# A change to a kernel

A Trainium2 kernel in raw Bass. Each change is traced through the code before it is run; then its result is given, and at the end why.

## The inputs

From the reference program:

~~~python
kernel_name = 'mk_cond_seq_d2_seqx_r8_4e9589'
~~~

The reference program's inputs, by name, type and shape:

~~~text
x: float32 [16, 128, 144]
cond_1152: float32 [16, 144]
L0_cond_w_adaln: float32 [144, 864]
L0_cond_b_adaln: float32 [864]
L0_cond_w_qkv: float32 [144, 432]
L0_cond_b_qkv: float32 [432]
L0_cond_w_proj: float32 [144, 144]
L0_cond_b_proj: float32 [144]
L0_cond_w_gate: float32 [144, 4]
L0_cond_w1: float32 [4, 144, 576]
L0_cond_b1: float32 [4, 576]
L0_cond_w2: float32 [4, 576, 144]
L0_cond_b2: float32 [4, 144]
L1_cond_ln1_w: float32 [144]
L1_cond_ln1_b: float32 [144]
L1_cond_wq: float32 [144, 144]
L1_cond_wk: float32 [144, 144]
L1_cond_wv: float32 [144, 144]
L1_cond_wo: float32 [144, 144]
L1_cond_wo_b: float32 [144]
L1_cond_ln2_w: float32 [144]
L1_cond_ln2_b: float32 [144]
L1_cond_fc1_w: float32 [144, 576]
L1_cond_fc1_b: float32 [576]
L1_cond_fc2_w: float32 [576, 144]
L1_cond_fc2_b: float32 [144]
L1_cond_ada_w: float32 [144, 864]
L1_cond_ada_b: float32 [864]
~~~

## The kernel

This version passes the check below. Parts that the changes do not touch are left out, as marked.

~~~python
from contextlib import ExitStack
import concourse.bass as bass
from concourse import mybir
ALU = mybir.AluOpType
ACT = mybir.ActivationFunctionType
AX = mybir.AxisListType
F32 = mybir.dt.float32
F32R = mybir.dt.float32r
BF16 = mybir.dt.bfloat16
P = 128
BATCH, SEQ, C = 16, 128, 144
HEADS, HD = 16, 9
EXPERTS, HID = 4, 576
SCALE = HD ** -0.5
EPS = (1e-6, 1e-5)
CM = P
CR = C - CM
SLOT = 32
NS = P // SLOT
G = 4
NG = BATCH // G
# ... lines 22 to 28 stand in the diff
MROWS = SROWS + 2
CT = HD * HEADS
ROWS8 = 8 * HEADS
VW = 32
MT0 = EXPERTS * HID // P
MT1 = 5
MSET = (0, 1, 3, 4)
def build(nc, x, cond, w_adaln, b_adaln, w_qkv, b_qkv, w_proj, b_proj, w_gate, w1, b1, w2, b2,
          ln1_w, ln1_b, wq, wk, wv, wo, wo_b, ln2_w, ln2_b, fc1_w, fc1_b, fc2_w, fc2_b,
          ada_w, ada_b, out):
    qk_dram = nc.dram_tensor("qk_scratch", [G, 2, PARTS, CT, SEQ], BF16).ap()
    gate_dram = nc.dram_tensor("gate_scratch", [2, 2, BATCH, C], F32).ap()
    with ExitStack() as ctx:
        def sb(name, shape, dt=F32):
            return ctx.enter_context(nc.sbuf_tensor(name, shape, dt))
        def sem(name):
            return ctx.enter_context(nc.semaphore(name))
        bank = [ctx.enter_context(nc.psum_tensor(f"bank{i}", [P, 512], F32)) for i in range(8)]
        S_BANK, ST_BANK, O_BANK, PREP, SMALL = (0, 1), (2, 3), (4, 5), bank[6], bank[7]
        MOD_BANK = (bank[0][:, 0:P], PREP[:, 0:P])
        GATE_BANK = (bank[4][:, 0:2 * C], PREP[:, P:P + 2 * C])
        START_BANK = (PREP, bank[1], bank[2])
# ... lines 51 to 78 left out
        g_att = sb("g_att", [P, G, C])
        g_mlp = sb("g_mlp", [P, G, C])
# ... lines 81 to 119 left out
        QA = sb("QA", [P, G, HEADS, SEQ], BF16)
        KA = sb("KA", [P, G, HEADS, SEQ], BF16)
        V = sb("V", [P, G, HEADS, VW])
        v_last = sb("v_last", [P, C])
        mx = sb("mx", [P, HEADS])
        mp = sb("mp", [P, 2, HEADS], BF16)
        mT = sb("mT", [2 * HEADS, SEQ], BF16)
# ... lines 127 to 130 left out
        aT = sb("aT", [P, SEQ])
        aTr = sb("aTr", [CR + 1, SEQ])
# ... lines 133 to 135 left out
        lmax = sb("lmax", [P, G])
        beat = sb("beat", [P, EXPERTS, G, EXPERTS])
        cnt = sb("cnt", [P, G, EXPERTS])
        sel = sb("sel", [P, G, EXPERTS])
        dl = sb("dl", [P, G, EXPERTS])
        ex = sb("ex", [P, G, EXPERTS])
        es = sb("es", [P, G, EXPERTS])
        den = sb("den", [P, G])
        rden = sb("rden", [P, G])
        cw = sb("cw", [P, G, EXPERTS])
        bw2 = sb("bw2", [P, 2, C])
        bias2 = sb("bias2", [P, 2, C])
        acc = sb("acc", [P, C])
        names = """ld_x0 ld_x ld_c ld_ada0 ld_ada1 ld_ln ld_qkv0 ld_qkv1 ld_wo ld_w1 ld_f1 ld_w2
            zeroed pooled silu cond_T cond_c mod_mm mod_done gate_c gate_st wsplit qk_weights split_s
            stats_s sums_s vars_s aggr_s rstd_s normed T_done h_main h_hi h_rest r_hi h_ready
            qk_mm part_a part_r part_b part_c scr_w v_mm v_ready v3_ready
            s_mm max_s msplit mt_mm mt_c m_ld st_mm exp_s pv_mm o_ev o_T rinv_s an_s a_T a_c
            proj_mm att_t x_att g_att_ld g_mlp_ld gate_x cw_b mix_s mod_read
            gl_mm gl_c lg_T gate_s gate_e cw_s b2_s w1_mm gelu w2_mm acc_s acc_g x_mlp
            f1_mm f1_gelu f2_mm f2_t st_out""".split()
        s = {n: sem(n) for n in names}
        qk_ld = [sem(f"qk_ld{j}") for j in range(G)]
        def need(eng, name, value):
            if isinstance(value, int) and value <= 0:
                return
            eng.wait_ge(s[name], value)
        def xt(t):
            return xs[:, bass.ds(t * C, C)] if not isinstance(t, int) else xs[:, t * C:(t + 1) * C]
        def col(tile, ph, t):
            return tile[:, ph, t:t + 1] if isinstance(t, int) else tile[:, ph, bass.ds(t, 1)]
        def following(ph, g):
            if isinstance(g, int) and g == NG - 1:
                return (ph + 1, 0) if ph < 3 else None
            return ph, g + 1
        def attention_order(first, last, mod_too=False):
            tail = mlp_prefix(last)
            for pos in range(0 if first else -AHEAD, QUADS * (G + 1) if last else QUADS * G - AHEAD):
                k, q = pos // QUADS, pos % QUADS
                own = k < G
                if pos + LEAD < QUADS * G or (own and not last):
# ... lines 177 to 184 stand in the diff
                    yield "LOAD", (0, 2)
                if pos - 1 < QUADS * G and not (first and pos == 0):
                    yield "PV", pos - 1
                if q == 2 and (k + 1 < G or (own and not last)):
                    yield "MAX_T", k + 1
                if not (first and k < 1) and q > 0:
# ... lines 191 to 216 stand in the diff
        def mlp_prefix(last):
            if not last:
                return None
            return [[("MLP", s_) for s_ in part] for part in
                    (OVERLAP[0:2], OVERLAP[2:3], OVERLAP[3:4], OVERLAP[4:])]
        OVERLAP = [("GATE_LOAD", 0), ("UP", 0), ("UP", 1), ("UP", 2), ("UP", 3), ("NORM", 1), ("NORM_APPLY", 1)]
        def attention_start(L):
            if L == 0:
                for t in range(3):
                    yield "QK", t
                    yield "QK_PARTS", t
                for j in range(G):
                    yield "LOAD", (0, j)
                yield "V", (0, 0)
                yield "V", (0, 1)
            yield "NORM", 1
            yield "NORM_APPLY", 1
            for p in range(LEAD):
                yield "MAX", p
                if p == 2:
                    yield "H_MAIN", 1
                if p == 4:
                    yield "H_REST", 1
# ... lines 240 to 246 stand in the diff
                if not (last and L == 1):
                    yield "NORM", 1
                    yield "NORM_APPLY", 1
            tiles = MT0 if L == 0 else MT1
            for m in range(tiles):
                if L == 0 and m == 4:
                    yield "LOGITS", 0
                if not (first and m < 4):
                    yield "UP", m
                if L == 0 and m == 6:
                    yield "LOGITS_T", 0
                if L == 0 and m == 10:
                    yield "MIX", 0
            if L == 1:
                between = {0: [("H_MAIN", 1)], 1: [("H_REST", 1)], 2: [("H_SPLIT", 1)]}
            else:
                between = {1: [("H_MAIN", 1)], 2: [("H_REST", 1)], 3: [("H_SPLIT", 1)]}
            if last:
                between = {-1: [("H_MAIN", 1)], 0: [("H_REST", 1)], 1: [("H_SPLIT", 1)],
                           2: [("START", ("QK", 0))],
                           3: [("START", ("QK_PARTS", 0)), ("START", ("QK", 1))],
                           4: [("START", ("QK_PARTS", 1)), ("START", ("QK", 2))],
                           5: [("START", ("QK_PARTS", 2)), ("START", ("V", (0, 0)))]
                           + [("START", ("LOAD", (0, j))) for j in range(G)],
                           6: [("START", ("V", (0, 1)))]} if L == 0 else {}
# ... lines 272 to 275 left out
        def phases(eng, setup, attention, mlp):
# ... lines 277 to 285 left out
            for L in range(2):
                for what, i in attention_start(L):
                    attention(what, i, L, 0, True)
                group(attention_order(True, False, mod_too=L == 0), attention, L, 0)
                with eng.Fori(1, NG - 1) as g:
                    group(attention_order(False, False), attention, L, g)
                group(attention_order(False, True), attention, L, NG - 1)
                group(mlp_order(L, True, False), mlp, L, 0)
                with eng.Fori(1, NG - 1) as g:
                    group(mlp_order(L, False, False), mlp, L, g)
                group(mlp_order(L, False, True), mlp, L, NG - 1)
        def after(ph, g):
            return (ph + 1, 0) if isinstance(g, int) and g == NG - 1 else (ph, g + 1)
        def inputs_used(eng, ph, g):
            if isinstance(g, int) and g == 0:
                ph, g = ph - 1, NG
            if ph in (0, 2):
                need(eng, "v_mm", 2 * (NG * (ph // 2) + g))
# ... lines 304 to 314 left out
        def _(sp):
# ... lines 316 to 319 left out
            def load_ada(L, w, b):
                done = s[f"ld_ada{L}"]
                sp.dma_start(ada_m[L], w[0:CM, :]).then_inc(done, 16)
                sp.dma_start(ada_r[L][0:CR, :], w[CM:C, :]).then_inc(done, 16)
                sp.dma_start(ada_r[L][CR:CR + 1, :], b.unsqueeze(0)).then_inc(done, 16)
# ... lines 325 to 344 left out
            def load_late(step):
# ... lines 346 to 366 left out
                if step == 3:
# ... lines 368 to 377 left out
                    sp.dma_start(b2_sb[:, :, :], b2.partition_broadcast(P)).then_inc(s["ld_w2"], 16)
# ... lines 379 to 383 left out
            def wait_loads(a):
                if not isinstance(a, int) or a > 0:
                    sp.wait_ge(qk_ld[G - 1], QK_LOADS * a)
            def store_parts(a, t):
# ... lines 388 to 390 left out
                for which, lo, n, row in (((t - 1, 0, ROWS8, 0),) if t > 0 else
                                          ((0, 0, HEADS, ROWS8), (1, HEADS, HEADS, ROWS8))):
                    for p in range(PARTS):
                        sp.dma_start(qk_dram[:, which, p, row:row + n, :].rearrange("j c t -> c j t"),
                                     parts[lo:lo + n, t, p, :].rearrange("c (j t) -> c j t", j=G)
                                     ).then_inc(s["scr_w"], 16)
            def load_qk(a, j):
                slot_free = 16 * a - 16 + 4 * j + 4
                if not isinstance(a, int):
                    slot_free = sp.snap(slot_free)
                need(sp, "st_mm", slot_free)
                if j == 0:
                    need(sp, "scr_w", 192 * (a + 1))
                sp.dma_start(QA[0:SROWS, j, :, :].rearrange("p h t -> p (h t)"),
                             qk_dram[j, 0].rearrange("s (d h) t -> (s d) (h t)", h=HEADS)
                             .partition_broadcast(PARTS)).then_inc(qk_ld[j], 16)
                for p in range(PARTS):
                    r = p * PARTS * HD
# ... lines 409 to 419 stand in the diff
                             gates[:, L, :].rearrange("b (w c) -> b w c", w=2)).then_inc(s["gate_st"], 16)
                need(sp, "gate_st", 16 * (L + 1))
# ... lines 422 to 430 stand in the diff
                    if i == MOD_STEPS - 1:
                        store_gates(1)
                if L == 0 and what == "H_REST" and isinstance(g, int) and g == NG - 1:
                    load_late(3)
                nxt = a if start else a + 1
                if what == "QK_PARTS":
                    store_parts(nxt, i)
                if what == "LOAD":
                    load_qk(a + i[0], i[1])
# ... lines 440 to 446 stand in the diff
                    ov = out.rearrange("b p c -> p b c")
                    dst = ov[:, t:t + G, :] if isinstance(g, int) else ov[:, bass.ds(t, G), :]
                    src = xs[:, t * C:(t + G) * C] if isinstance(g, int) \
                        else xs[:, bass.ds(t * C, G * C)]
                    sp.dma_start(dst, src.rearrange("p (b c) -> p b c", c=C)).then_inc(s["st_out"], 16)
            phases(sp, lambda: None, attention, mlp)
            sp.wait_ge(s["st_out"], 16 * NG)
        @block.gpsimd
        def _(pool):
            gp = nc.gpsimd
            gp.memset(ident[:, :], 0.0)
            gp.memset(identb[:, :], 0.0)
            gp.memset(xr[:, :, :, :], 0.0)
            gp.memset(minus_half[:, :], -0.5)
            gp.memset(lnr[:, 0:1], 1.0)
# ... lines 462 to 469 left out
            gp.memset(V[:, :, :, :], 0.0).then_inc(s["pooled"], 1)
            pool.wait_ge(s["pooled"], 3)
            gp.memset(V[:, :, :, HD:HD + 1], 1.0)
# ... lines 473 to 479 left out
            def split(n, hi, lo, rest, src, srcr):
                gp.tensor_tensor(lo[:, :], src, hi[:, :].bitcast(F32),
# ... lines 482 to 487 left out
                                     ALU.subtract).then_inc(s["split_s"], 1)
                    pool.wait_ge(s["split_s"], 3 * n + 2 + i)
            def inverse_deviation(ph, g):
                n = NG * ph + g
                need(pool, "aggr_s", n + 1)
                gp.tensor_tensor(rstd[:, :], var_eps[:, :], minus_half[:, :],
                                 ALU.pow).then_inc(s["rstd_s"], 1)
            def part_c(a, t):
                n = rows(t)
                need(pool, "part_b", 3 * a + t + 1)
                gp.tensor_tensor(parts[0:n, t, 2, :], resid[0:n, :], parts[0:n, t, 1, :],
                                 ALU.subtract).then_inc(s["part_c"], 1)
            def attention(what, i, L, g, start=False):
                a = NG * L + g
                if what == "NORM":
# ... lines 503 to 509 stand in the diff
                    else:
                        split(1, wg_hi, wg_lo, wg_r, sg[:, :], sgr[:, :])
                        split(2, f1_hi, f1_lo, f1_r, sf, sfr)
            def mlp(what, i, L, g):
                if what == "NORM":
                    inverse_deviation(*after(2 * L + 1, g))
                if what != "MIX":
                    return
                if isinstance(g, int) and g == 0:
                    pool.wait_ge(s["ld_w2"], NW2)
                for j in range(G):
                    t = G * g + j
                    if j == 0:
                        need(pool, "cw_s", g + 1)
                    wcol = cw[:, j, :].unsqueeze(2).to_broadcast([P, EXPERTS, C])
# ... lines 525 to 541 left out
        def _(act):
            sc = nc.scalar
            def h_main(ph, g):
                n = NG * ph + g
                inputs_used(act, ph, g)
                if isinstance(n, int) and n == 0:
                    act.wait_ge(s["mod_read"], 1)
                need(act, "T_done", 2 * n + 1)
                for j in range(G):
                    t = G * g + j
                    last = sc.activation(h32[:, j * SEQ:(j + 1) * SEQ], PREP[:, j * SEQ:(j + 1) * SEQ],
                                         ACT.Identity, bias=col(b_main, ph, t), scale=col(a_main, ph, t))
                last.then_inc(s["h_main"], 1)
            def h_round(ph, g, rest):
                n = NG * ph + g
                if rest:
                    need(act, "h_rest", n + 1)
                    sc.copy(hR[:, :], r32[:, :]).then_inc(s["r_hi"], 1)
                else:
                    need(act, "h_main", n + 1)
                    sc.copy(hhi[:, :], h32[:, :]).then_inc(s["h_hi"], 1)
            def part_a(a, t, src):
                n = rows(t)
                if t == 0:
                    need(act, "scr_w", 192 * a)
                need(act, "qk_mm", 3 * a + t + 1)
                sc.copy(parts[0:n, t, 0, :], src[0:n, :]).then_inc(s["part_a"], 1)
            def part_b(a, t):
                n = rows(t)
                need(act, "part_r", 3 * a + t + 1)
                sc.copy(parts[0:n, t, 1, :], resid[0:n, :]).then_inc(s["part_b"], 1)
            def v_out(a, k):
                need(act, "v_mm", 2 * a + k + 1)
                if isinstance(a, int) and a == 0 and k == 0:
                    act.wait_ge(s["pooled"], 4)
                if k == 0:
                    need(act, "pv_mm", 16 * (a - 1) + 12)
                    sc.copy(V[:, 0:G - 1, :, 0:HD].rearrange("p j h d -> p (j h) d"),
                            PREP[:, 0:(G - 1) * C].rearrange("p (h d) -> p h d", d=HD)
# ... lines 581 to 587 stand in the diff
                sc.copy(V[:, G - 1, :, 0:HD],
                        v_last[:, :].rearrange("p (h d) -> p h d", d=HD)).then_inc(s["v3_ready"], 1)
            def m_out(B):
                need(act, "mt_mm", B + 1)
                need(act, "m_ld", 16 * B)
                sc.copy(mT[:, :], SMALL[0:2 * HEADS, 0:SEQ // 2].bitcast(BF16)).then_inc(s["mt_c"], 1)
            def m_store(B, j):
                need(act, "mt_c", B + 1)
                act.dma_start(QA[SROWS:MROWS, j, :, :], mT[:, :]).then_inc(s["m_ld"], 16)
            def exp_quad(qi, q):
                need(act, "st_mm", qi + 1)
                need(act, "pv_mm", qi - 1)
                sc.activation(pr[:, q % 2, :], bank[ST_BANK[q % 2]][:, :], ACT.Exp,
                              scale=SCALE).then_inc(s["exp_s"], 1)
            def o_out(B, j):
                need(act, "pv_mm", 4 * B + 4)
                need(act, "o_T", B)
                sc.copy(osb[:, :], bank[O_BANK[j % 2]][:, :]).then_inc(s["o_ev"], 1)
            def a_out(B, o_bank):
                need(act, "a_T", B + 1)
                need(act, "proj_mm", B)
                sc.copy(aT[:, :], o_bank[:, 0:SEQ])
                sc.copy(aTr[:, :], o_bank[0:CR + 1, SEQ:2 * SEQ]).then_inc(s["a_c"], 1)
            def gates_out(L):
                act.wait_ge(s["mod_mm"], 3 * L + 3)
                if L == 1:
                    act.wait_ge(s["mod_read"], 2)
                for w in range(2):
                    sc.copy(gates[:, L, w * C:(w + 1) * C],
                            GATE_BANK[L][0:BATCH, w * C:(w + 1) * C]).then_inc(s["gate_c"], 1)
            def setup():
                act.wait_ge(s["ld_c"], 16)
                sc.activation(c_tmp[:, C:2 * C], c_nat[:, 0:C], ACT.Exp, scale=-1.0).then_inc(s["silu"], 1)
                act.wait_ge(s["cond_T"], 1)
                sc.copy(cT[:, :], SMALL[:, 0:BATCH])
                sc.copy(cTr[:, :], SMALL[0:CR + 1, BATCH:2 * BATCH]).then_inc(s["cond_c"], 1)
            def attention(what, i, L, g, start=False):
                a = NG * L + g
# ... lines 626 to 636 left out
                if what == "V":
                    v_out(a + i[0], i[1])
                if what == "V3":
                    v_take(a)
                if what == "H_MAIN":
                    h_main(*after(2 * L, g))
                if what in ("H_REST", "H_SPLIT"):
                    h_round(*after(2 * L, g), what == "H_SPLIT")
                if what == "QK":
                    part_a(nxt, i, START_BANK[i] if start else PREP)
                if what == "QK_PARTS":
                    part_b(nxt, i)
                if what == "MOD" and i == MOD_STEPS - 1:
                    gates_out(1)
                if L == 0 and isinstance(g, int) and g == NG - 1:
                    if what == "NORM":
                        act.wait_ge(s["ld_w1"], 16 * (2 + 3 * NS))
# ... lines 654 to 660 stand in the diff
                            last = sc.copy(dst, src)
                        last.then_inc(s["wsplit"], 1)
            def mlp(what, i, L, g):
                if what == "LOGITS":
                    need(act, "gl_mm", g + 1)
                    need(act, "lg_T", g)
                    sc.copy(lgT[:, :], SMALL[0:EXPERTS, :]).then_inc(s["gl_c"], 1)
                if what == "UP" and L == 0:
                    if i == 0 and isinstance(g, int) and g == 0:
                        act.wait_ge(s["split_s"], 9)
                    if i == 0:
                        need(act, "w2_mm", 8 * g)
                    need(act, "w1_mm", MT0 * g + i + 1)
                    sc.activation(hid[:, i * GT:(i + 1) * GT], bank[i % 4][:, :],
                                  ACT.Gelu_apprx_tanh).then_inc(s["gelu"], 1)
                if what == "UP" and L == 1:
                    if i == 0:
                        need(act, "w2_mm", 8 * NG)
# ... lines 679 to 681 left out
                    dst = hid[:, i * GT:(i + 1) * GT] if i < 4 else hid4[0:n, :]
                    sc.activation(dst, bank[i % 4][0:n, :], ACT.Gelu).then_inc(s["f1_gelu"], 1)
                if what == "MIX":
                    need(act, "gate_e", g + 1)
                    sc.activation(ex[:, :, :], dl[:, :, :], ACT.Exp).then_inc(s["gate_x"], 1)
                if what == "H_MAIN":
                    h_main(*after(2 * L + 1, g))
                if what in ("H_REST", "H_SPLIT"):
                    h_round(*after(2 * L + 1, g), what == "H_SPLIT")
# ... lines 691 to 698 left out
        def _(dve):
            v = nc.vector
            done = [0]
            def step(ins):
                done[0] += 1
                ins.then_inc(s["mod_done"], 1)
                dve.wait_ge(s["mod_done"], done[0])
            def weights(L):
                dve.wait_ge(s["ld_qkv%d" % L], NQKV[L])
                for src, dst in ((sq[L], wp32), (sqr[L], wr32)):
                    sv = src[:, 0:2 * C].rearrange("p (w h d) -> p w d h", w=2, d=HD)
                    for w in range(2):
                        v.tensor_copy(dst[:, w * ROWS8:(w + 1) * ROWS8].rearrange("p (d h) -> p d h", d=8),
                                      sv[:, w, 0:8, :])
                    last = v.tensor_copy(dst[:, 2 * ROWS8:2 * C].rearrange("p (w h) -> p w h", w=2),
# ... lines 714 to 727 left out
            def modulation(L):
# ... lines 729 to 746 left out
                v.tensor_copy(c_tmp[:, 0:1], c_tmp[:, C:C + 1]).then_inc(s["mod_read"], 1)
            def norm(ph, g):
                n = NG * ph + g
                if ph == 0:
                    if isinstance(g, int) and g == 0:
# ... lines 752 to 754 left out
                elif ph == 2:
                    need(dve, "x_mlp", G * g + G)
                else:
                    need(dve, "x_att", BATCH * (ph // 2) + G * g + G)
# ... lines 759 to 774 left out
            def norm_apply(ph, g):
                n = NG * ph + g
                need(dve, "rstd_s", n + 1)
                need(dve, "T_done", 2 * n)
                if isinstance(n, int) and n == 0:
# ... lines 780 to 788 left out
            def h_rest(ph, g):
                n = NG * ph + g
                need(dve, "T_done", 2 * n + 2)
                inputs_used(dve, ph, g)
                for j in range(G):
                    t = G * g + j
                    last = v.tensor_scalar(r32[:, j * SEQ:(j + 1) * SEQ], PREP[:, j * SEQ:(j + 1) * SEQ],
                                           col(a_rest, ph, t), col(b_rest, ph, t), ALU.mult, ALU.add)
                last.then_inc(s["h_rest"], 1)
            def h_split(ph, g):
                n = NG * ph + g
# ... lines 800 to 802 left out
                half = slice(2 * SLOT, P)
                v.tensor_tensor(hR[half, :], r32[half, :], hR[half, :].bitcast(F32),
                                ALU.subtract).then_inc(s["h_ready"], 1)
            def part_r(a, t, src):
# ... lines 807 to 809 left out
                v.tensor_tensor(resid[0:n, :], src[0:n, :], parts[0:n, t, 0, :],
                                ALU.subtract).then_inc(s["part_r"], 1)
            def row_max(B, q):
# ... lines 813 to 815 left out
                v.tensor_reduce(mx[:, HQ * q:HQ * (q + 1)],
                                bank[S_BANK[q % 2]][:, :].rearrange("p (h k) -> p h k", k=SEQ),
                                AX.X, ALU.max).then_inc(s["max_s"], 1)
            def max_split(B):
                need(dve, "max_s", 4 * B + 4)
                need(dve, "mt_mm", B)
                v.tensor_copy(mp[:, 0, :], mx[:, :]).then_inc(s["msplit"], 1)
                need(dve, "msplit", 2 * B + 1)
                v.tensor_tensor(mp[:, 1, :], mx[:, :], mp[:, 0, :], ALU.subtract).then_inc(s["msplit"], 1)
                need(dve, "msplit", 2 * B + 2)
            def normalise(B, o_bank):
                need(dve, "o_T", B + 1)
                ov = o_bank[:, :].rearrange("p (h w) -> p h w", w=VW)
                v.reciprocal(rinv[:, :], ov[:, :, HD]).then_inc(s["rinv_s"], 1)
                need(dve, "rinv_s", B + 1)
                need(dve, "a_T", B)
                v.tensor_tensor(an[:, 0:C].rearrange("p (h d) -> p h d", d=HD), ov[:, :, 0:HD],
                                rinv[:, :].unsqueeze(2).to_broadcast([P, HEADS, HD]),
                                ALU.mult).then_inc(s["an_s"], 1)
# ... lines 835 to 842 stand in the diff
            def gating(g):
                n = 4 * g
                need(dve, "lg_T", g + 1)
                need(dve, "cw_b", g)
                v.tensor_copy(lg[:, :, :].rearrange("p j e -> p (j e)"),
                              SMALL[:, 0:G * EXPERTS]).then_inc(s["gate_s"], 1)
                need(dve, "gate_s", n + 1)
                v.tensor_reduce(lmax[:, :], lg[:, :, :], AX.X, ALU.max)
                for e in range(EXPERTS):
                    for lo, hi, op in ((0, e, ALU.is_gt), (e + 1, EXPERTS, ALU.is_ge)):
                        if lo < hi:
                            last = v.tensor_tensor(beat[:, e, :, lo:hi],
                                                   lg[:, :, e:e + 1].to_broadcast([P, G, hi - lo]),
                                                   lg[:, :, lo:hi], op)
                last.then_inc(s["gate_s"], 1)
                need(dve, "gate_s", n + 2)
# ... lines 859 to 861 left out
                v.tensor_reduce(cnt[:, :, :], beat[:, :, :, :].rearrange("p b j e -> p j e b"),
                                AX.X, ALU.add).then_inc(s["gate_s"], 1)
                need(dve, "gate_s", n + 3)
                v.tensor_scalar(sel[:, :, :], cnt[:, :, :], 1.5, None, ALU.is_lt).then_inc(s["gate_s"], 1)
                need(dve, "gate_s", n + 4)
            def mixing(g):
                need(dve, "gate_x", g + 1)
                v.tensor_tensor(es[:, :, :], ex[:, :, :], sel[:, :, :], ALU.mult).then_inc(s["cw_b"], 1)
                need(dve, "cw_b", g + 1)
                v.tensor_reduce(den[:, :], es[:, :, :], AX.X, ALU.add).then_inc(s["mix_s"], 1)
                need(dve, "mix_s", 2 * g + 1)
                v.reciprocal(rden[:, :], den[:, :]).then_inc(s["mix_s"], 1)
                need(dve, "mix_s", 2 * g + 2)
# ... lines 875 to 878 left out
            def experts_residual(g, j, pair):
                t = G * g + j
                if j == 0 and pair == 0:
                    need(dve, "cw_s", g + 1)
                    need(dve, "g_mlp_ld", 16 * (g + 1))
                if pair == 0:
                    need(dve, "b2_s", 3 * t + 3)
                for e in (2 * pair, 2 * pair + 1):
# ... lines 887 to 889 left out
                    src = bank[O_BANK[e // 2]][:, (e % 2) * C:(e % 2 + 1) * C]
                    v.scalar_tensor_tensor(acc[:, :], src, cw[:, j, e:e + 1],
# ... lines 892 to 896 left out
                v.tensor_tensor(tmp[:, :], acc[:, :], g_mlp[:, j, :], ALU.mult).then_inc(s["acc_g"], 1)
                need(dve, "acc_g", t + 1)
                v.tensor_tensor(xt(t), xt(t), tmp[:, :], ALU.add).then_inc(s["x_mlp"], 1)
            def mlp_residual(g, j):
                t = G * g + j
                if j == 0:
                    need(dve, "g_mlp_ld", 16 * (NG + g + 1))
                need(dve, *(("x_att", 2 * BATCH) if isinstance(t, int) and t == 0
                            else ("x_mlp", BATCH + t)))
                need(dve, "f2_mm", t + 1)
                v.tensor_tensor(tmp[:, :], bank[O_BANK[j % 2]][:, 0:C], g_mlp[:, j, :],
                                ALU.mult).then_inc(s["f2_t"], 1)
                need(dve, "f2_t", t + 1)
                v.tensor_tensor(xt(t), xt(t), tmp[:, :], ALU.add).then_inc(s["x_mlp"], 1)
# ... lines 911 to 930 left out
            def attention(what, i, L, g, start=False):
                a = NG * L + g
                B = G * a
                if what == "NORM":
# ... lines 935 to 937 left out
                if what == "H_REST":
                    h_rest(*after(2 * L, g))
                if what == "H_SPLIT":
                    h_split(*after(2 * L, g))
                if what == "QK":
                    part_r(a if start else a + 1, i, START_BANK[i] if start else PREP)
# ... lines 944 to 947 left out
                if what == "MOD" and i == MOD_STEPS - 1:
                    modulation(1)
                if L == 0 and what == "H_SPLIT" and isinstance(g, int) and g == NG - 1:
# ... lines 951 to 955 left out
            def mlp(what, i, L, g):
                if what == "NORM":
# ... lines 958 to 960 left out
                if what == "H_REST":
                    h_rest(*after(2 * L + 1, g))
                if what == "H_SPLIT":
# ... lines 964 to 975 left out
        def _(pe):
            te = nc.tensor
            def transposes(ph, g, rest):
                n = NG * ph + g
# ... lines 980 to 984 left out
                for j in range(G):
                    src = xr[:, j, :, :].rearrange("p s c -> p (s c)") if rest else xn[:, j, :]
                    last = te.transpose(PREP[:, j * SEQ:(j + 1) * SEQ], src, ident[:, :])
                last.then_inc(s["T_done"], 1)
            def product(dst, hi, lo, rest, cols):
                te.matmul(dst, lo[:, cols], hhi[:, :], start=True, stop=False)
                te.matmul(dst, hi[:, cols], hlo[:, :], start=False, stop=False)
                te.matmul(dst, rest[:, cols], hR[:, :], start=False, stop=False)
                return te.matmul(dst, hi[:, cols], hhi[:, :], start=False, stop=True)
            def qk(ph, g, a, L, t, dst):
                if t == 0:
                    need(pe, "h_ready", NG * ph + g + 1)
                    need(pe, "qk_weights", L + 1)
                if dst is PREP:
                    need(pe, "part_r", 3 * a + t)
                cols = slice((t - 1) * ROWS8, t * ROWS8) if t > 0 else slice(2 * ROWS8, 2 * C)
                product(dst[0:rows(t), :], wqk_hi[L], wqk_lo[L], wqk_r[L], cols).then_inc(s["qk_mm"], 1)
            def values(a, L, k):
# ... lines 1003 to 1011 stand in the diff
            def scores(a, B, j, q):
                qi = 4 * B + q
                need(pe, "max_s", qi - 1)
                if q == 0:
                    pe.wait_ge(qk_ld[j], QK_LOADS * (a + 1))
                for i in range(HQ):
                    h = HQ * q + i
                    last = te.matmul(bank[S_BANK[q % 2]][:, i * SEQ:(i + 1) * SEQ],
                                     QA[0:SROWS, j, h, :], KA[0:SROWS, j, h, :], start=True, stop=True)
                last.then_inc(s["s_mm"], 1)
            def scores_T(B, j, q):
                need(pe, "exp_s", 4 * B + q - 1)
                if q == 0:
                    need(pe, "m_ld", 16 * (B + 1))
                for i in range(HQ):
                    h = HQ * q + i
                    last = te.matmul(bank[ST_BANK[q % 2]][:, i * SEQ:(i + 1) * SEQ],
                                     KA[0:MROWS, j, h, :], QA[0:MROWS, j, h, :], start=True, stop=True)
                last.then_inc(s["st_mm"], 1)
            def weigh(a, B, j, q):
                need(pe, "exp_s", 4 * B + q + 1)
                if q == 0:
                    need(pe, "att_t", B - 1)
                    need(pe, *(("v3_ready", a + 1) if j == G - 1 else ("v_ready", 2 * a + 1)))
                for i in range(HQ):
                    last = te.matmul(bank[O_BANK[j % 2]][SLOT * i:SLOT * (i + 1), q * SEQ:(q + 1) * SEQ],
                                     V[:, j, HQ * q + i, :], pr[:, q % 2, i * SEQ:(i + 1) * SEQ],
                                     start=True, stop=True)
                last.then_inc(s["pv_mm"], 1)
            def out_T(B, o_bank):
                need(pe, "o_ev", B + 1)
                for q in range(QUADS):
                    last = te.transpose(o_bank[:, q * SEQ:(q + 1) * SEQ], osb[:, q * SEQ:(q + 1) * SEQ],
                                        ident[:, :])
                last.then_inc(s["o_T"], 1)
            def max_T(B):
                need(pe, "msplit", 2 * B + 2)
                need(pe, "mt_c", B)
                te.transpose(SMALL[0:2 * HEADS, 0:SEQ // 2].bitcast(BF16),
                             mp[:, :, :].rearrange("p s h -> p (s h)"), identb[:, :]).then_inc(s["mt_mm"], 1)
            def att_T(B, o_bank):
                need(pe, "an_s", B + 1)
                te.transpose(o_bank[:, 0:SEQ], an[:, 0:CM], ident[:, :])
                te.transpose(o_bank[0:CR + 1, SEQ:2 * SEQ], an[:, CM:C + 1], ident[:, :]).then_inc(s["a_T"], 1)
            def project(L, B, o_bank):
                need(pe, "a_c", B + 1)
                te.matmul(o_bank[:, 0:C], aTr[:, :], wo_r[L][:, :], start=True, stop=False)
                te.matmul(o_bank[:, 0:C], aT[:, :], wo_m[L][:, :], start=False,
                          stop=True).then_inc(s["proj_mm"], 1)
            def modulation(L, steps):
                pe.wait_ge(s[f"ld_ada{L}"], NADA)
                bk = MOD_BANK[L]
                def modulate(dst, lo, n):
                    te.matmul(dst, ada_m[L][:, lo:lo + n], cT[:, :], start=True, stop=False)
                    return te.matmul(dst, ada_r[L][:, lo:lo + n], cTr[:, :], start=False, stop=True)
                for i in steps:
# ... lines 1068 to 1076 left out
                    for w, k in enumerate((2, 5)):
                        dst = GATE_BANK[L][0:BATCH, w * C:(w + 1) * C]
                        te.matmul(dst, cT[:, :], ada_m[L][:, k * C:(k + 1) * C], start=True, stop=False)
                        te.matmul(dst, cTr[:, :], ada_r[L][:, k * C:(k + 1) * C], start=False,
                                  stop=True).then_inc(s["mod_mm"], 1)
            def setup():
                pe.wait_ge(s["pooled"], 2)
                pe.wait_ge(s["silu"], 2)
                te.transpose(SMALL[:, 0:BATCH], c_nat[:, 0:CM], ident[0:BATCH, 0:BATCH])
                te.transpose(SMALL[0:CR + 1, BATCH:2 * BATCH], c_nat[:, CM:C + 1],
                             ident[0:BATCH, 0:BATCH]).then_inc(s["cond_T"], 1)
                pe.wait_ge(s["cond_c"], 1)
                modulation(0, range(4))
                transposes(0, 0, False)
                transposes(0, 0, True)
                modulation(0, (4,))
# ... lines 1093 to 1101 stand in the diff
                    if what == "PV" and i == 0:
                        need(pe, "gate_c", 2)
# ... lines 1104 to 1110 stand in the diff
                if what == "QK":
                    if start:
                        qk(2 * L, g, a, L, i, START_BANK[i])
                    else:
                        qk(2 * L, g + 1, a + 1, L, i, PREP)
                if what == "V":
                    if L == 0 and not start and i == (0, 0):
                        pe.wait_ge(s["mod_read"], 2)
                        pe.wait_ge(s["gate_c"], 4)
                    values(a + i[0], L, i[1])
                if what == "MOD":
                    need(pe, "part_r", 3 * (a + 2))
                    modulation(1, (i,))
                if what == "MAX":
                    scores(a + i // (QUADS * G), B + i // QUADS, i // QUADS % G, i % QUADS)
                if what == "SCORE":
                    scores_T(B + i // QUADS, i // QUADS % G, i % QUADS)
                if what == "PV":
                    weigh(a + i // (QUADS * G), B + i // QUADS, i // QUADS % G, i % QUADS)
# ... lines 1130 to 1135 stand in the diff
                if what == "PROJ":
                    project(L, B + i, bank[O_BANK[i % 2]])
            def up(L, g, m):
                count, done, tiles = ("w1_mm", "gelu", MT0) if L == 0 else ("f1_mm", "f1_gelu", MT1)
                if m == 0:
                    need(pe, "h_ready", NG * (2 * L + 1) + g + 1)
                    need(pe, "split_s", 9)
                    need(pe, "exp_s", 64 * (L + 1))
                    need(pe, "max_s", 64 * (L + 1))
                need(pe, done, tiles * g + (m - 3 if m >= 4 else 0))
                n = P if L == 0 or m < 4 else HID - 4 * P
                hi, lo, rest = (w1_hi, w1_lo, w1_r) if L == 0 else (f1_hi, f1_lo, f1_r)
                last = product(bank[m % 4][0:n, :], hi, lo, rest, slice(m * P, m * P + n))
                last.then_inc(s[count], 1)
            def down_experts(g, j, pair):
                t = G * g + j
                tok = slice(j * SEQ, (j + 1) * SEQ)
# ... lines 1153 to 1155 left out
                for e in (2 * pair, 2 * pair + 1):
                    dst = bank[O_BANK[pair]][:, (e % 2) * C:(e % 2 + 1) * C]
                    for i in range(MT1):
                        at = (e * HID // P + i) * GT + j * SEQ
                        last = te.matmul(dst, hid[:, at:at + SEQ], w2_sb[:, MT1 * e + i, :],
                                         start=(i == 0), stop=(i == MT1 - 1))
                last.then_inc(s["w2_mm"], 1)
            def down(g, j):
# ... lines 1164 to 1167 left out
                dst = bank[O_BANK[j % 2]][:, 0:C]
                for m in range(MT1):
                    n = P if m < 4 else HID - 4 * P + 1
                    src = hid[:, m * GT + j * SEQ:m * GT + (j + 1) * SEQ] if m < 4 \
                        else hid4[0:n, j * SEQ:(j + 1) * SEQ]
                    last = te.matmul(dst, src, f2_sb[0:n, m, :], start=(m == 0), stop=(m == MT1 - 1))
                last.then_inc(s["f2_mm"], 1)
            def mlp(what, i, L, g):
                ph = 2 * L + 1
                if what == "LOGITS":
                    need(pe, "h_ready", NG * ph + g + 1)
                    need(pe, "split_s", 9)
                    need(pe, "mt_c", BATCH)
                    need(pe, "gate_s", 4 * g)
                    product(SMALL[0:EXPERTS, :], wg_hi, wg_lo, wg_r,
                            slice(0, EXPERTS)).then_inc(s["gl_mm"], 1)
                if what == "LOGITS_T":
                    for j in range(G):
                        last = te.transpose(SMALL[:, j * EXPERTS:(j + 1) * EXPERTS],
                                            lgT[:, j * SEQ:(j + 1) * SEQ], ident[0:EXPERTS, 0:EXPERTS])
# ... lines 1188 to 1192 left out
                if what == "DOWN":
                    if isinstance(g, int) and g == 0 and i == 0:
                        pe.wait_ge(s["ld_w2"], NW2)
                        need(pe, "att_t", BATCH * (L + 1))
# ... lines 1197 to 1200 left out
                if what == "H_MAIN":
                    transposes(*after(ph, g), False)
                if what == "H_REST":
# ... lines 1204 to 1211 left out
def kernel(**inputs):
# ... lines 1213 to 1222 left out
    out = nc.dram_tensor("out", (BATCH, SEQ, C), F32, kind="ExternalOutput").ap()
    build(nc, *args, out)
    return run_bass_kernel_spmd(nc, [arrays], core_ids=[0]).results[0]["out"]
~~~

## The check

Each version is built for the chip and then run in the instruction-level simulator with its race detector on. The run must end, and the outputs must be finite and agree with the reference within bounds. A version can fail by a data race, a semaphore race, a deadlock, NaN or inf, wrong values, a read of memory that it has not written, or a refusal by the build. The simulator fills memory that was never written with NaN and refuses most reads of bytes that still belong to an earlier tile. The race detector takes semaphore waits and drains, with what follows from them, as order. Queue order serves between TensorE's matmuls and transposes, except in the row-tile case below; on another engine it does not order a compute instruction's write after an earlier compute instruction's read, whatever the distance. It also counts as data races, when nothing orders them, two engines on one PSUM bank and 32-partition quadrant, reads included; two matmuls from different row tiles of one tiling mode into one bank and quadrant; and two Pool instructions in which different Q7 cores both read or both write the same 16 partitions, the cores being counted from each operand's start partition. A wait on an engine's compute instruction covers its earlier compute instructions. Most reads of SBUF or PSUM bytes last written under another tensor's name are refused, padding included.

## Change 1, to the kernel above

~~~diff
--- before.py
+++ after.py
@@ -22,7 +22,7 @@
 GT = G * SEQ
 QUADS = 4
 HQ = HEADS // QUADS
-AHEAD = 4
+AHEAD = 5
 LEAD = 6
 PARTS = 3
 SROWS = PARTS * PARTS * HD
@@ -177,8 +177,8 @@
                     yield "MAX", pos + LEAD
                 if own:
                     yield "SCORE", pos
-                if not last and pos in (2, 3, 4):
-                    yield "QK_PARTS", pos - 2
+                if not last and pos in (1, 2, 3):
+                    yield "QK_PARTS", pos - 1
                 if not last and pos in (4, 8):
                     yield "LOAD", (1, pos // 4 - 1)
                 if pos == -4:
@@ -191,26 +191,28 @@
                     yield ("OUT_T", "ATT_T", "PROJ")[q - 1], k - 1
                 if q == 2 and (k + 1 < G or (own and not last)):
                     yield "MAX_STORE", k + 1
+                if pos == -5:
+                    yield "NORM", 1
                 if pos == -4:
                     yield "V", (0, 0)
-                    yield "NORM", 1
-                if pos == -3:
                     yield "V", (0, 1)
                     yield "NORM_APPLY", 1
+                if pos == -3:
+                    yield "H_MAIN", 1
                 if pos == -2:
-                    yield "H_MAIN", 1
+                    yield "H_REST", 1
                 if pos == -1:
                     yield "LOAD", (0, 3)
-                    yield "H_REST", 1
+                    yield "GATE_LOAD", 0
+                    yield "H_SPLIT", 1
                 if pos == 0:
                     yield "V3", 0
-                    yield "H_SPLIT", 1
-                if pos == 3:
-                    yield "GATE_LOAD", 0
-                if not last and pos in (1, 2, 3):
-                    yield "QK", pos - 1
-                if mod_too and 7 <= pos < 7 + MOD_STEPS:
-                    yield "MOD", pos - 7
+                if pos == 4:
+                    yield "GATE_LOAD", 1
+                if not last and pos in (0, 1, 2):
+                    yield "QK", pos
+                if mod_too and 5 <= pos < 5 + MOD_STEPS:
+                    yield "MOD", pos - 5
                 if not own:
                     yield from tail[q]
         MOD_STEPS = 5
@@ -240,7 +242,8 @@
                 if p == 3:
                     yield "MAX_T", 0
                     yield "MAX_STORE", 0
-            yield "STARTED", 0
+            yield "H_SPLIT", 1
+            yield "GATE_LOAD", 0
         def mlp_order(L, first, last):
             if not first:
                 yield "GATE_LOAD", 0
@@ -409,11 +412,19 @@
                     sp.dma_start(KA[r:r + PARTS * HD, j, :, :].rearrange("p h t -> p (h t)"),
                                  qk_dram[j, 1, p].rearrange("(d h) t -> d (h t)", h=HEADS)
                                  .partition_broadcast(PARTS)).then_inc(qk_ld[j], 16)
-            def load_gate(L, which, g, dst, name, done, count):
-                need(sp, done, count)
-                src = gate_dram[L, which, bass.ds(G * g, G), :] if not isinstance(g, int) \
-                    else gate_dram[L, which, G * g:G * (g + 1), :]
-                sp.dma_start(dst[:, :, :], src.partition_broadcast(P)).then_inc(s[name], 16)
+            def gate_rows(L, which, g, lo, n):
+                t = G * g + lo
+                return gate_dram[L, which, t:t + n, :] if isinstance(t, int) \
+                    else gate_dram[L, which, bass.ds(t, n), :]
+            def load_gate_att(L, g, part):
+                need(sp, "x_att", G * (NG * L + g) - (1 - part))
+                lo, n = ((0, G - 1), (G - 1, 1))[part]
+                sp.dma_start(g_att[:, lo:lo + n, :],
+                             gate_rows(L, 0, g, lo, n).partition_broadcast(P)).then_inc(s["g_att_ld"], 16)
+            def load_gate_mlp(L, g):
+                need(sp, "x_mlp", G * (NG * L + g))
+                sp.dma_start(g_mlp[:, :, :],
+                             gate_rows(L, 1, g, 0, G).partition_broadcast(P)).then_inc(s["g_mlp_ld"], 16)
             def store_gates(L):
                 need(sp, "gate_c", 2 * L + 2)
                 sp.dma_start(gate_dram[L].rearrange("w b c -> b w c"),
@@ -422,9 +433,9 @@
             def attention(what, i, L, g, start=False):
                 a = NG * L + g
                 if what == "GATE_LOAD":
-                    load_gate(L, 0, g, g_att, "g_att_ld", "x_att", G * a)
-                if L == 0 and what == "STARTED":
-                    store_gates(0)
+                    if start and L == 0:
+                        store_gates(0)
+                    load_gate_att(L, g, i)
                 if what == "MOD":
                     if i < 3:
                         load_late(i)
@@ -440,7 +451,7 @@
             def mlp(what, i, L, g):
                 m = NG * L + g
                 if what == "GATE_LOAD":
-                    load_gate(L, 1, g, g_mlp, "g_mlp_ld", "x_mlp", G * m)
+                    load_gate_mlp(L, g)
                 if what == "DOWN" and i == G - 1 and L == 1:
                     need(sp, "x_mlp", G * m + G)
                     t = G * g
@@ -503,7 +514,8 @@
                     inverse_deviation(*after(2 * L, g))
                 if what == "QK_PARTS":
                     part_c(a if start else a + 1, i)
-                if L == 0 and isinstance(g, int) and g == NG - 1 and what in ("H_SPLIT", "GATE_LOAD"):
+                if L == 0 and isinstance(g, int) and g == NG - 1 \
+                        and (what == "H_SPLIT" or what == "GATE_LOAD" and i == 1):
                     pool.wait_ge(s["wsplit"], 2 if what == "H_SPLIT" else 3)
                     if what == "H_SPLIT":
                         split(0, w1_hi, w1_lo, w1_r, s1, s1r)
@@ -581,7 +593,7 @@
                             ).then_inc(s["v_ready"], 1)
                 else:
                     need(act, "v3_ready", a)
-                    sc.copy(v_last[:, :], PREP[:, 0:C]).then_inc(s["v_ready"], 1)
+                    sc.copy(v_last[:, :], SMALL[:, 0:C]).then_inc(s["v_ready"], 1)
             def v_take(a):
                 need(act, "v_ready", 2 * a + 2)
                 need(act, "pv_mm", 16 * a)
@@ -654,7 +666,7 @@
                         sc.copy(w1_hi[:, :], s1).then_inc(s["wsplit"], 1)
                     if what == "H_SPLIT":
                         sc.copy(w1_r[:, :], s1r).then_inc(s["wsplit"], 1)
-                    if what == "GATE_LOAD":
+                    if what == "GATE_LOAD" and i == 1:
                         act.wait_ge(s["ld_f1"], 16 * (1 + 2 * NS))
                         for dst, src in ((wg_hi[:, :], sg[:, :]), (wg_r[:, :], sgr[:, :]),
                                          (f1_hi[:, :], sf), (f1_r[:, :], sfr)):
@@ -835,8 +847,8 @@
                 need(dve, "an_s", B + 1)
             def attention_residual(a, t, B, j, o_bank):
                 need(dve, "proj_mm", B + 1)
-                if j == 0:
-                    need(dve, "g_att_ld", 16 * (a + 1))
+                if j in (0, G - 1):
+                    need(dve, "g_att_ld", 32 * a + (16 if j == 0 else 32))
                 v.tensor_tensor(tmp[:, :], o_bank[:, 0:C], g_att[:, j, :], ALU.mult).then_inc(s["att_t"], 1)
                 need(dve, "att_t", B + 1)
                 v.tensor_tensor(xt(t), xt(t), tmp[:, :], ALU.add).then_inc(s["x_att"], 1)
@@ -1003,9 +1015,9 @@
                 if k == 0:
                     need(pe, "part_r", 3 * a + 3)
                 else:
-                    need(pe, "v_ready", 2 * a + 1)
+                    need(pe, "mt_c", G * a)
                 for c, j in enumerate(((0, 1, 2), (3,))[k]):
-                    dst, tok = PREP[:, c * C:(c + 1) * C], slice(j * SEQ, (j + 1) * SEQ)
+                    dst, tok = (PREP, SMALL)[k][:, c * C:(c + 1) * C], slice(j * SEQ, (j + 1) * SEQ)
                     te.matmul(dst, h32[:, tok], sq[L][:, 2 * C:3 * C], start=True, stop=False)
                     last = te.matmul(dst, hR[:, tok], wv_r[L][:, :], start=False, stop=True)
                 last.then_inc(s["v_mm"], 1)
@@ -1093,9 +1105,10 @@
             def attention(what, i, L, g, start=False):
                 a = NG * L + g
                 B = G * a
+                if L == 1 and start and what == "V":
+                    need(pe, "gate_s", 4 * NG)
                 if L == 1 and start and what == "MAX" and i == 0:
                     need(pe, "gelu", MT0 * NG)
-                    need(pe, "gate_s", 4 * NG)
                 if L == 1 and what == "PV" and i == 0 and isinstance(g, int) and g == 0:
                     need(pe, "acc_s", 4 * BATCH)
                 if L == 0 and isinstance(g, int) and g == 0 and not start:
@@ -1104,7 +1117,7 @@
                     if what == "PROJ" and i == 0:
                         need(pe, "ld_wo", 16 * 6)
                 if what == "H_MAIN":
-                    need(pe, "v_ready", 2 * a + 2)
+                    need(pe, "v_ready", 2 * a + 1)
                     transposes(*after(2 * L, g), False)
                 if what == "H_REST":
                     transposes(*after(2 * L, g), True)
@@ -1130,6 +1143,8 @@
                 if what == "OUT_T":
                     out_T(B + i, bank[O_BANK[i % 2]])
                 if what == "MAX_T":
+                    if i == 0:
+                        need(pe, "v_ready", 2 * a + 2)
                     max_T(B + i)
                 if what == "ATT_T":
                     att_T(B + i, bank[O_BANK[i % 2]])
~~~

### Trace

1. The hunks, in order.
 - AHEAD goes 4→5, so groups split at position 11.
 - QK_PARTS moves to positions 1–3.
 - NORM, V, H_MAIN, H_REST, H_SPLIT, GATE_LOAD, QK and MOD move in `attention_order`.
 - `attention_start` ends with H_SPLIT and GATE_LOAD 0.
 - `load_gate` splits: g_att is loaded as rows 0–2 (part 0) and row 3 (part 1), both on `g_att_ld`.
 - SP dispatch: `store_gates(0)` now runs inside the start GATE_LOAD.
 - Pool and ACT weight splits run only on GATE_LOAD 1.
 - `v_out` k=1 reads SMALL (bank 7) instead of PREP.
 - The residual waits on `g_att_ld` at j=0 and j=3.
 - `values` k=1 writes SMALL after `mt_c`.
 - PE waits change for V at L=1 start, H_MAIN and MAX_T 0.

2. Does the AHEAD seam lose or repeat a position? The first group runs 0..10, a middle group −5..10, the last −5..20. Position 10 yields MAX 16, which is quad 0 of a+1; the next group's −5 yields MAX 1. The start covers MAX 0..5 and position 0 yields MAX 6. SCORE −5 gives B−2, j=2, q=3, and PV −6 gives a−1, j=2, q=2. Position −5 has k=−2, q=3, so PROJ −3 (j=1) runs there, once. The seam is sound.

3. Is SMALL free when V k=1 writes it? At position −4 of group a, PE waits `need(pe, "mt_c", G * a)`. MAX_T runs at positions −2, 2, 6, 10, so 4a transposes precede and ACT has copied every one of them. For a=0 the wait is empty, but setup waited `cond_c` after ACT read SMALL. For L=1 start, a=4: `mt_c` 16 and `need(pe, "gate_s", 4 * NG)` = 16, four per gating call, cover DVE's last read of the logits. Closed.

4. Is SMALL read out before it is overwritten again? MAX_T 0 is yielded at position −2, or at p=3 of the start, and waits `v_ready` 2a+2, the k=1 copy. LOGITS comes later on PE, after MAX_T 0 of a=3 waited for 8. ACT's copy needs `v3_ready` a, given at position 0 of the previous group, so no cycle forms. Closed by the MAX_T wait.

5. Is PREP safe with H_MAIN's wait reduced to `v_ready` 2a+1? Only k=0 now lies in PREP and the first increment follows its copy. h32 is overwritten by ACT after `inputs_used`, `v_mm` 2(a+1), which includes both V products. QK 0 at position 0 waits `h_ready`; QK 1 waits `part_r` 3(a+1)+1, and so on. MOD at 5..9 follows QK 2 at position 2 and waits `part_r` 3(a+2). The next group's V waits `mod_read` 2 and `gate_c` 4. These hold.

6. Do the Pool/ACT weight splits still pair? In the last L=0 group NORM is at −5, H_SPLIT at −1, GATE_LOAD 1 at 4; GATE_LOAD 0 is excluded on both engines by `i == 1`. The order of `wsplit` 2 then 3 is kept.

7. Are the g_att slots protected from overwriting? Part 0 of group a waits `x_att` 4a−1: residuals j=0..2 of a−1 are complete (PROJ −2 at position −1). Part 1 waits 4a: j=3 of a−1 is complete (PROJ −1 at position 3). For a=1 these are 3 and 4; for a=7, 27 and 28. The slots are disjoint and the write-after-read order holds. The DMA shapes are [P,3,C] and [P,1,C], both legal.

8. Do the `g_att_ld` waits identify one load? The waits are `32 * a + (16 if j == 0 else 32)`.
 First trip, a=0: part 0 is issued at the start of attention. At position 4 SP issues part 1 after `need(sp, "x_att", 0)`, which `need` skips. DVE waits for 16 at PROJ 0, position 7. Does anything make part 0 complete before part 1 is issued? SP never waits on `g_att_ld`; its printed waits between are on `st_mm`, `scr_w` and loads. If none of them covers part 0, both DMAs can be outstanding on one semaphore.
 The Trainium skill's DMA page says completion is not FIFO per issuing engine, and that two DMAs in flight sharing a semaphore let a wait pass before the earlier one has landed. In that case part 1 (one row) can supply increments toward the j=0 count while rows 0–2 are still arriving.

9. Middle trip, a=1: part 0 is issued after `x_att` 3, part 1 after `x_att` 4. The fourth residual of a=0 waits `g_att_ld` 32, which does not include part 0 of a=1 by identity. j=0 waits 48. Conversely, j=3 of a=0 waits 32 = part 0 + part 1 of a=0, but part 0 of a=1 may start once j=2 finished, when only 16 had been waited for. If no wait of SP between them covers part 1, it may still be in flight, and the j=3 count is then ambiguous. The last trip, a=7, repeats the first kind with 240.

10. Did the old pattern have this? The old single load of a waited `x_att` 4a, which follows j=0 of a−1 and its wait for 16a, so only one load was ever in flight. The `qk_ld` loads have one semaphore per j and each wait takes a full total. `m_out` waits `m_ld` 16B before the next store. The new waits differ in kind from those.

11. Which `a` reaches the residual for PROJ −1 (j=3)? The dispatch line is left out (951–955). With the current group's a, j=3 would wait for a load that itself waits for j=3; with a+i//G it would not. The printed lines do not decide it.

12. Weighing: SMALL, PREP, position shifts and splits close. The open fault is step 8: if none of SP's waits covers part 0, `g_att_ld` has two unordered DMAs in flight while DVE waits at the intermediate count. It is expected to be reported as a semaphore race, ahead of the data race on g_att it implies. The undecided argument of step 11 leaves a smaller chance of a deadlock. A pass could come if same-queue DMA completions counted as ordered; the skill's DMA page says completion is not FIFO per issuing engine.

Verdict before the run: it fails with a semaphore race (chance of passing: 22 in 100).

### Result

The version failed with a semaphore race.

~~~text
SemaphoreRace: DVE (I-2844) waits for semaphore $163 g_att_ld >= 64, which can be met by SP (I-282) (incremented it to 64) and also by SP (I-232) (incremented it to 80): on hardware the wait may pass after either.
~~~

## Trying a fix

Step 9 found it, in its second case, one trip later: DVE's `g_att_ld` wait for 64 is `32 * a + 32` at a=1, j=3. I-282, part 1 of a=1, makes 64; I-232, part 0 of a=2, makes 80 and waits only for `x_att` 7, before that residual.

~~~diff
--- before.py
+++ after.py
@@ -152,5 +152,5 @@
             qk_mm part_a part_r part_b part_c scr_w v_mm v_ready v3_ready
             s_mm max_s msplit mt_mm mt_c m_ld st_mm exp_s pv_mm o_ev o_T rinv_s an_s a_T a_c
-            proj_mm att_t x_att g_att_ld g_mlp_ld gate_x cw_b mix_s mod_read
+            proj_mm att_t x_att g_att_ld g_att_ld3 g_mlp_ld gate_x cw_b mix_s mod_read
             gl_mm gl_c lg_T gate_s gate_e cw_s b2_s w1_mm gelu w2_mm acc_s acc_g x_mlp
             f1_mm f1_gelu f2_mm f2_t st_out""".split()
@@ -421,5 +421,6 @@
                 lo, n = ((0, G - 1), (G - 1, 1))[part]
                 sp.dma_start(g_att[:, lo:lo + n, :],
-                             gate_rows(L, 0, g, lo, n).partition_broadcast(P)).then_inc(s["g_att_ld"], 16)
+                             gate_rows(L, 0, g, lo, n).partition_broadcast(P)
+                             ).then_inc(s[("g_att_ld", "g_att_ld3")[part]], 16)
             def load_gate_mlp(L, g):
                 need(sp, "x_mlp", G * (NG * L + g))
@@ -849,5 +850,5 @@
                 need(dve, "proj_mm", B + 1)
                 if j in (0, G - 1):
-                    need(dve, "g_att_ld", 32 * a + (16 if j == 0 else 32))
+                    need(dve, "g_att_ld" if j == 0 else "g_att_ld3", 16 * (a + 1))
                 v.tensor_tensor(tmp[:, :], o_bank[:, 0:C], g_att[:, j, :], ALU.mult).then_inc(s["att_t"], 1)
                 need(dve, "att_t", B + 1)
~~~

Each part now has its own count. Part 0 of a+1 waits for `x_att` 4a+3, which follows the j=0 wait; part 1 of a+1 waits for 4a+4, which follows the j=3 wait. So neither semaphore has two loads outstanding. One semaphore more fits in the 256 on the core, of which some are reserved. The count of 80 shows that the j=3 residual gets its own group's a. The remaining risk is a later fault in the moved V, MOD or START steps. Chance of passing: 80 in 100.

The patched version passed the check.

The run confirms that separate counts cure the race; it ran no chip. Each part's next load is ordered after the wait on its last one. No extra wait is added and the split with its early part 0 stays; the price is one more semaphore. The forecast's remaining risk, in the moved V, MOD and START steps, did not appear, though no run tested those hunks alone. The printed code shows no other place to mend.

## Why change 1 failed

The deciding rule is in the message, and the Trainium skill's DMA page agrees: completion is not FIFO per issuing engine, and loads in flight together that separate waits must tell apart need separate semaphores. Before the change, one load per group waited for a residual that followed the wait on the previous load. On a chip j=3 could multiply by stale bytes of `g_att` row 3, so the failure would do harm there (not run).

The trace in hindsight. The forecast was right. Step 12 rested it on step 8, but step 9 comes closest: its converse case is the reported pair one trip earlier. Step 8's pair at 16 is not the one reported.

Step 2 is false in "the last −5..20": `QUADS * (G + 1)` is 20 and exclusive, so the last group runs −5..19. Step 1 is too wide in "run only on GATE_LOAD 1": the `w1` split still runs on H_SPLIT.

Step 11 rested on left-out lines. The runs settle it: with the body's own a, part 1 of a=1 would wait for `x_att` 4 while the j=3 residual giving it waited for that same load, in the patched version too, which passed.

To carry over. When one DMA load is split into two that share a completion semaphore, check for each wait whether the other part's load, the next trip's included, can be issued before that wait passes without being ordered after the increments that the wait counts.
